# A change to a kernel

A Trainium2 kernel in raw Bass. Each change is traced through the code before it is run; then its result is given, and at the end why.

## The inputs

From the reference program:

~~~python
kernel_name = 'mk_xattn_seq_d4_seqx_r4_3291c4'
~~~

The reference program's inputs, by name, type and shape:

~~~text
x: float32 [16, 128, 256]
ctx_768: float32 [16, 128, 192]
mask_BxS2_if1: int32 [16, 128]
L0_xattn_ln1_g: float32 [256]
L0_xattn_ln1_b: float32 [256]
L0_xattn_a1_Wq: float32 [256, 1024]
L0_xattn_a1_Wk: float32 [256, 1024]
L0_xattn_a1_Wv: float32 [256, 1024]
L0_xattn_a1_Wo: float32 [1024, 256]
L0_xattn_a1_bo: float32 [256]
L0_xattn_ln2_g: float32 [256]
L0_xattn_ln2_b: float32 [256]
L0_xattn_a2_Wq: float32 [256, 1024]
L0_xattn_a2_Wk: float32 [192, 1024]
L0_xattn_a2_Wv: float32 [192, 1024]
L0_xattn_a2_Wo: float32 [1024, 256]
L0_xattn_a2_bo: float32 [256]
L0_xattn_ln3_g: float32 [256]
L0_xattn_ln3_b: float32 [256]
L0_xattn_ff_Wp: float32 [256, 2048]
L0_xattn_ff_bp: float32 [2048]
L0_xattn_ff_Wo: float32 [1024, 256]
L0_xattn_ff_bo: float32 [256]
L1_xattn_Wq: float32 [256, 2048]
L1_xattn_Wk: float32 [192, 2048]
L1_xattn_Wv: float32 [192, 2048]
L1_xattn_Wo: float32 [2048, 256]
L1_xattn_gamma: float32 [256]
L1_xattn_beta: float32 [256]
L2_xattn_Wq: float32 [256, 1024]
L2_xattn_Wk: float32 [192, 1024]
L2_xattn_Wv: float32 [192, 1024]
L2_xattn_Wo: float32 [1024, 256]
L2_xattn_bo: float32 [256]
L2_xattn_gamma: float32 [256]
L2_xattn_beta: float32 [256]
L3_xattn_Wq1: float32 [256, 1024]
L3_xattn_Wk1: float32 [256, 1024]
L3_xattn_Wv1: float32 [256, 1024]
L3_xattn_Wo1: float32 [1024, 256]
L3_xattn_bo1: float32 [256]
L3_xattn_Wq2: float32 [256, 1024]
L3_xattn_Wk2: float32 [192, 1024]
L3_xattn_Wv2: float32 [192, 1024]
L3_xattn_Wo2: float32 [1024, 256]
L3_xattn_bo2: float32 [256]
L3_xattn_Wp: float32 [256, 2048]
L3_xattn_bp: float32 [2048]
L3_xattn_W2: float32 [1024, 256]
L3_xattn_b2: float32 [256]
L3_xattn_g1: float32 [256]
L3_xattn_be1: float32 [256]
L3_xattn_g2: float32 [256]
L3_xattn_be2: float32 [256]
L3_xattn_g3: float32 [256]
L3_xattn_be3: float32 [256]
~~~

## The kernel

This version passes the check below. Parts that the changes do not touch are left out, as marked.

~~~python
from contextlib import ExitStack
import concourse.bass as bass
from concourse import mybir
ALU = mybir.AluOpType
ACT = mybir.ActivationFunctionType
F32 = mybir.dt.float32
F32R = mybir.dt.float32r
I32 = mybir.dt.int32
AX_X = mybir.AxisListType.X
P = 128
B = 16
D = 256
DC = 192
DB = DC - P
INNER = 1024
HD = 64
PAIRS = INNER // P
# ... lines 18 to 20 left out
GROUPS = B // 2
GT = 2 * P
# ... lines 23 to 25 left out
CH = 1024
SELF, CROSS, FF, L1 = "self", "cross", "ff", "l1"
KIND = [SELF, CROSS, FF, L1, CROSS, SELF, CROSS, FF]
LAST = len(KIND) - 1
L1PH = KIND.index(L1)
# ... lines 31 to 44 left out
BIASES = ["L0_xattn_a1_bo", "L0_xattn_a2_bo", "L0_xattn_ff_bo", None, "L2_xattn_bo",
          "L3_xattn_bo1", "L3_xattn_bo2", "L3_xattn_b2"]
HIDDEN_BIAS = {2: "L0_xattn_ff_bp", 7: "L3_xattn_bp"}
Q_SCALE = [HD ** -0.5, HD ** -0.5, None, None, 1.0, HD ** -0.5, HD ** -0.5, None]
# ... lines 49 to 52 left out
A_CHUNKS = [{SELF: 6, CROSS: 6, FF: 4, L1: 0}[k] for k in KIND]
B_CHUNKS = [{SELF: 2, CROSS: 2, FF: 2, L1: 0}[k] for k in KIND]
def before(counts, ph):
    return sum(counts[:ph])
def attends(ph):
    return ph <= LAST and KIND[ph] in (SELF, CROSS)
LOOP = 2
# ... lines 60 to 62 left out
    after = later(ph, g, left, 1)
# ... lines 64 to 66 left out
        after = later(ph, g, left, 2)
# ... lines 68 to 70 left out
    after = later(ph, g, left, 1)
    return None if after[0] in (L1PH, LAST + 1) and left == 0 else after
# ... lines 73 to 88 left out
def opening_uses(ph):
    if attends(ph) and not (ph and attends(ph - 1)):
        return 12 + PREP_USES[KIND[ph]] + (PREP_USES[KIND[ph]] if ph == 0 else 0)
    return 12 if KIND[ph] == L1 else 0
G_BASE = []
# ... lines 94 to 117 left out
def build(nc, t, out):
    with ExitStack() as ctx:
        def sb(name, shape, dt=F32):
            return ctx.enter_context(nc.sbuf_tensor(name, shape, dt))
        def sem(name):
            return ctx.enter_context(nc.semaphore(name))
        X = sb("X", [P, B, D])
        XB = sb("XB", [P, 2, D])
        WAh, WAl = sb("WAh", [P, 6 * CH], F32R), sb("WAl", [P, 6 * CH], F32R)
        WBh, WBl = sb("WBh", [P, 2 * CH], F32R), sb("WBl", [P, 2 * CH], F32R)
        raw = sb("raw", [P, 8 * CH])
        big = sb("big", [P, 8 * CH])
# ... lines 130 to 137 left out
        ident = sb("ident", [P, P])
        bo_rows = sb("bo_rows", [P, 9, D])
# ... lines 140 to 145 left out
        sa, sc, rstd = sb("sa", [P, 3, 2]), sb("sc", [P, 2, 2]), sb("rstd", [P, 4, 2])
        pstats, pmeans, pve = sb("pstats", [P, 2, 6]), sb("pmeans", [P, 2]), sb("pve", [P, 2])
        psa, psc, prstd = sb("psa", [P, 3, 2]), sb("psc", [P, 2, 2]), sb("prstd", [P, 4, 2])
        Q = big[:, 0:2 * CH].rearrange("p (f n) -> p f n", f=PAIRS)
# ... lines 150 to 162 stand in the diff
        U_hi, U_lo = (Oh, WBh), (Ol, WBl)
        raw_q1 = raw[:, 0:4 * CH].rearrange("p (c n) -> p c n", c=2)
        raw_k1 = raw[:, 4 * CH:8 * CH].rearrange("p (c n) -> p c n", c=2)
        raw_v1 = big[:, 0:4 * CH].rearrange("p (c n) -> p c n", c=2)
        raw_o1 = big[:, 4 * CH:8 * CH].rearrange("p (c n) -> p c n", c=16)
        NA = 12 * P
        psS = [ctx.enter_context(nc.psum_tensor(f"psS{i}", [P, 512], F32)) for i in range(3)]
        psT = ctx.enter_context(nc.psum_tensor("psT", [P, 512], F32))
        psO = [ctx.enter_context(nc.psum_tensor(f"psO{i}", [P, 512], F32)) for i in range(2)]
        psG = [ctx.enter_context(nc.psum_tensor(f"psG{i}", [P, 512], F32)) for i in range(2)]
# ... lines 173 to 178 stand in the diff
        mask_loaded = sem("mask_loaded")
# ... lines 180 to 185 stand in the diff
        g_drained = [sem("g_drained0"), sem("g_drained1")]
        ln_step = sem("ln_step")
# ... lines 188 to 194 left out
        ones_ready = sem("ones_ready")
# ... lines 196 to 208 left out
        post_step = sem("post_step")
        post_done = sem("post_done")
        pre_turned, pre_q, pre_k = sem("pre_turned"), sem("pre_q"), sem("pre_k")
        pre_full, pre_hi, pre_lo = sem("pre_full"), sem("pre_hi"), sem("pre_lo")
        MOMENT_STEPS = 9 + 9
        LN_STEPS = 2 + MOMENT_STEPS
        POST_STEPS = 2 + MOMENT_STEPS + 4
        def rows_of(ph):
            w = [t[n] for n in WEIGHTS[ph]]
            if KIND[ph] == FF:
                yield raw[:, 0:4 * CH].rearrange("p (c n) -> p c n", c=2), w[0].rearrange("(c p) n -> p c n", p=P)
                yield raw[:, 6 * CH:8 * CH].rearrange("p (c n) -> p c n", c=8), w[1].rearrange("(c p) n -> p c n", p=P)
                return
            if KIND[ph] == L1:
                yield raw_q1, w[0].rearrange("(c p) n -> p c n", p=P)
                yield raw_k1[:, 0, :], w[1][0:P, :]
                yield raw_k1[0:DB, 1, :], w[1][P:DC, :]
                return
            yield raw[:, 0:2 * CH].rearrange("p (c n) -> p c n", c=2), w[0].rearrange("(c p) n -> p c n", p=P)
            for n in (1, 2):
                to = raw[:, 2 * n * CH:(2 * n + 2) * CH].rearrange("p (c n) -> p c n", c=2)
                if KIND[ph] == SELF:
                    yield to, w[n].rearrange("(c p) n -> p c n", p=P)
                else:
                    yield to[:, 0, :], w[n][0:P, :]
                    yield to[0:DB, 1, :], w[n][P:DC, :]
                    yield to[DB:P, 1, :], w[n][P:DC, :]
# ... lines 236 to 242 stand in the diff
            return before(B_CHUNKS, ph) + chunks
        def stacked(ph, c):
            return KIND[ph] == CROSS and c in (3, 5)
# ... lines 246 to 251 left out
        def product_parts(W, n):
            h, e = n % H1, n % 2
            ps = psG[n % 2]
            if n < H1:
                to = W[:, 0:2 * NA].rearrange("p (c n) -> p c n", c=2)
                of = ps[:, 0:2 * DC].rearrange("p (c n) -> p c n", c=2)
                return [(to[:, :, h * P:(h + 1) * P], of[:, :, 0:P]),
                        (to[:, :, CH + h * DB:CH + (h + 1) * DB], of[:, :, P:DC])]
            rows, at = slice(e * DB, (e + 1) * DB), 2 * NA + H1 * D + (h // 2) * D
            return [(W[:, 2 * NA + h * D:2 * NA + (h + 1) * D], ps[:, 0:D]),
                    (W[rows, at:at + D], ps[rows, D:2 * D])]
# ... lines 263 to 270 stand in the diff
        @block.sync
        def _(sp):
            def load_weights(ph):
                for to, src in rows_of(ph):
                    sp.dma_start(to, src).then_inc(raw_loaded, 16)
# ... lines 276 to 286 stand in the diff
            def body(ph, g, left):
                nxt = prepared(ph, g, left)
                if KIND[ph] == L1 and left:
                    load_context(ph, g + 1)
                elif nxt and KIND[nxt[0]] == CROSS:
                    load_context(*nxt)
                if ph == LAST:
                    for k in (0, 1):
                        sp.wait_ge(g_drained[k], halves_behind(ph, g))
                    sp.dma_start(out[bass.ds(2 * g, 2), :, :].rearrange("b p n -> p b n"),
# ... lines 297 to 303 stand in the diff
                    if KIND[ph] != L1:
                        sp.wait_ge(wa_split, wa_due(ph, A_CHUNKS[ph]))
                        sp.wait_ge(wb_split, wb_due(ph, B_CHUNKS[ph]))
                    load_weights(ph + 1)
                if ph + 1 == L1PH:
                    sp.wait_ge(g_full, uses_before(ph, 0))
                    sp.dma_start(raw_v1[:, 0, :], t["L1_xattn_Wv"][0:P, :]).then_inc(big_loaded, 16)
                    sp.dma_start(raw_v1[0:DB, 1, :], t["L1_xattn_Wv"][P:DC, :]).then_inc(big_loaded, 16)
                    sp.dma_start(raw_o1, t["L1_xattn_Wo"].rearrange("(c p) n -> p c n", p=P)).then_inc(big_loaded, 16)
                if attends(ph) and ph and not attends(ph - 1):
                    load_context(ph, 1)
                if ph == L1PH:
                    load_context(ph, 0)
                    sp.wait_ge(pre_turned, H1)
                    load_weights(ph + 1)
                    sp.wait_ge(pre_full, 2 * H1)
                    sp.dma_start(mask_row, t["mask_BxS2_if1"].rearrange("b n -> (b n)").unsqueeze(0)).then_inc(mask_loaded, 16)
                groups(sp, body, ph)
            sp.wait_ge(stored, 16 * GROUPS)
        @block.gpsimd
        def _(pool):
            pool.memset(ident[:, :], 0.0).then_inc(ident_ready, 1)
# ... lines 326 to 336 stand in the diff
                p4 = Pr[:, i % 4, :].rearrange("p (h n) -> p h n", h=4)
                pool.tensor_tensor(p4, p4, rsum[:, i % 4, :].unsqueeze(2).to_broadcast([P, 4, P]),
                                   ALU.mult).then_inc(p_ready, 1)
            def body(ph, g, left):
                if KIND[ph] != L1:
                    for k in (0, 1):
                        pool.wait_ge(g_drained[k], halves_before(ph, g))
                    if ph == L1PH + 1:
                        pool.wait_ge(post_done, B)
# ... lines 346 to 370 stand in the diff
            act.dma_start(norm_cols[:, :, :, :], t["norm_columns"]).then_inc(params_loaded, 16)
            act.dma_start(hid_cols[:, :, :], t["hidden_bias_columns"]).then_inc(params_loaded, 16)
            act.dma_start(bo_rows[:, :, :], t["bias_rows"].partition_broadcast(P)).then_inc(params_loaded, 16)
            def round_chunk(ph, c):
                if stacked(ph, c):
                    act.activation(WAl[0:DB, chunk(c)], raw[0:DB, chunk(c)], ACT.Copy, scale=0.0)
                    act.activation(WAl[DB:P, chunk(c)], raw[DB:P, chunk(c)], ACT.Copy).then_inc(wa_rounded, 1)
                else:
                    act.activation(WAh[:, chunk(c)], raw[:, chunk(c)], ACT.Copy).then_inc(wa_rounded, 1)
            def turn_x_batch(ph, b, use, k):
                ps = psG[k]
                act.wait_ge(g_full, use + 1)
                if KIND[ph] == L1:
                    act.activation(hTh[:, :, b * P:(b + 1) * P], ps[:, 0:GT].rearrange("p (c n) -> p c n", c=2),
                                   ACT.Copy).then_inc(x_turned, 1)
                    return
                for c in range(2):
                    ins = act.activation(hTh[:, c, b * P:(b + 1) * P], ps[:, c * P:(c + 1) * P], ACT.Identity,
                                         scale=norm_cols[:, ph, 0, c:c + 1], bias=norm_cols[:, ph, 1, c:c + 1])
# ... lines 390 to 410 left out
                ins.then_inc(exp_done, 1)
            def round_o(ph, g, o):
# ... lines 413 to 422 stand in the diff
                    rows = slice(e * HD, (e + 1) * HD)
                    ins = act.activation(K[rows, 2 * u:2 * u + 2, :, e, :],
                                         psG[1][rows, :].rearrange("p (f b n) -> p f b n", f=2, b=2), ACT.Copy)
                ins.then_inc(g_drained[1], 1)
            def drain_v(ph, half, use):
# ... lines 428 to 440 stand in the diff
                exps(ph, g, 0, psS[0])
                exps(ph, g, 1, psS[1])
                if proj:
                    drain_q(proj[0], 0, ub)
# ... lines 445 to 450 stand in the diff
                        drain_k(i // 2 if i == 6 else 1, ub + i + 1)
                    if i in (2, 4, 6):
                        round_o(ph, g, i // 2 - 1)
                    if proj and i == 7:
                        drain_v(proj[0], 0, ub + 9)
                    if left == 0 and i + 4 < A_CHUNKS[ph + 1]:
                        if i == 0:
                            act.wait_ge(g_full, uses_before(ph, g))
                        round_chunk(ph + 1, i + 4)
                    if left == 1 and i >= 6:
                        if i == 6:
                            act.wait_ge(raw_loaded, raw_due(ph + 1))
                            act.wait_ge(g_full, ub + 8)
# ... lines 464 to 474 left out
            def mlp(ph, g, left):
# ... lines 476 to 483 left out
                def round_hidden(m):
                    act.wait_ge(hidden_done, gh_due(ph, g, m + 1))
                    act.activation(Oh[:, m * GT:(m + 1) * GT], Uf[:, m % 4, :], ACT.Copy).then_inc(gh_done, 1)
# ... lines 487 to 492 stand in the diff
                    turn_x(*nxt, (ub, 0))
            def reassociated(ph, g, left):
                nxt, ub, qb = prepared(ph, g, left), uses_before(ph, g), quads_before(ph, g)
                at = l1_order(left).index
                def round_u(i):
# ... lines 498 to 500 left out
                    act.activation(U[:, CH + j * GT:CH + (j + 1) * GT], psO[1][:, 0:GT], ACT.Copy).then_inc(o_rounded, 1)
                exps(ph, g, 0, psS[0])
                exps(ph, g, 1, psS[1])
                exps(ph, g, 2, psS[2])
# ... lines 505 to 516 stand in the diff
                    drain_t(3, ub + at("T3"), 0)
                    turn_c(ph, (ub + at("C0"), 1))
# ... lines 519 to 521 left out
                    turn_x(*nxt, (ub + at("X0"), 0))
                if left == 0:
# ... lines 524 to 531 stand in the diff
                act.activation(TT[:, 2 * u:2 * u + 2, :], psG[k][:, :].rearrange("p (m n) -> p m n", m=2),
                               ACT.Copy, scale=D1 ** -0.5).then_inc(g_drained[k], 1)
            def round_product(n):
                h, e = n % H1, n % 2
                act.wait_ge(pre_full, n + 1)
                for to, of in product_parts(WAh, n):
# ... lines 538 to 545 stand in the diff
                    turn_x(0, 0, (0, 0))
            for ph in range(len(KIND)):
                if KIND[ph] == L1:
                    act.wait_ge(g_full, G_BASE[ph] - opening_uses(ph))
                    for n in range(2 * H1):
                        h, s = n % H1, n % 2
                        if n < H1:
# ... lines 553 to 555 left out
                            act.activation(Pr[:, 2 * s, :], psS[s][:, :], ACT.Copy).then_inc(pre_q, 1)
# ... lines 557 to 559 left out
                    turn_x(ph, 0, (G_BASE[ph] - 12, 0))
                    turn_c(ph, (G_BASE[ph] - 10, 0))
# ... lines 562 to 573 stand in the diff
                    turn_x(ph, 1, (G_BASE[ph] - prep, 0))
                    if KIND[ph] == CROSS:
                        turn_c(ph, (G_BASE[ph] - 2, 0))
                groups(act, bodies[KIND[ph]], ph)
        @block.vector
        def _(dve):
            def moments_part(step, done, st, m, y, a, c, e, n):
                if n == 0:
                    dve.wait_ge(step, done)
                    dve.tensor_tensor(a[:, 0, :], st[:, :, 1], st[:, :, 4], ALU.add).then_inc(step, 1)
                    dve.tensor_tensor(a[:, 1, :], st[:, :, 1], st[:, :, 4], ALU.subtract).then_inc(step, 1)
                    dve.tensor_tensor(a[:, 2, :], st[:, :, 2], st[:, :, 5], ALU.add).then_inc(step, 1)
                elif n == 1:
                    dve.wait_ge(step, done + 3)
                    dve.tensor_scalar(m, a[:, 0, :], 0.5, None, ALU.mult).then_inc(step, 1)
                    dve.scalar_tensor_tensor(c[:, 0, :], a[:, 1, :], 0.25, a[:, 1, :], ALU.mult, ALU.mult).then_inc(step, 1)
                    dve.tensor_scalar(c[:, 1, :], a[:, 2, :], 1.0 / D, EPS, ALU.mult, ALU.add).then_inc(step, 1)
                elif n == 2:
                    dve.wait_ge(step, done + 6)
                    dve.tensor_tensor(e, c[:, 0, :], c[:, 1, :], ALU.add).then_inc(step, 1)
                elif n == 3:
                    dve.wait_ge(step, done + 7)
                    dve.tensor_scalar(a[:, 0, :].bitcast(I32), e.bitcast(I32), 1, None, ALU.logical_shift_right).then_inc(step, 1)
                elif n == 4:
                    dve.wait_ge(step, done + 8)
                    dve.tensor_scalar(y[:, 0, :].bitcast(I32), a[:, 0, :].bitcast(I32), -1.0, MAGIC, ALU.mult, ALU.add).then_inc(step, 1)
                else:
                    k, at = divmod(n - 5, 3)
                    dve.wait_ge(step, done + 4 + n)
                    if at == 0:
                        dve.tensor_tensor(a[:, 0, :], y[:, k, :], y[:, k, :], ALU.mult).then_inc(step, 1)
                    elif at == 1:
                        dve.scalar_tensor_tensor(c[:, 0, :], a[:, 0, :], -0.5, e, ALU.mult, ALU.mult).then_inc(step, 1)
                    else:
                        dve.scalar_tensor_tensor(y[:, k + 1, :], c[:, 0, :], 1.5, y[:, k, :], ALU.add, ALU.mult).then_inc(step, 1)
            NORM_PARTS = 16
            def norm_part(ph, g, n):
                done = LN_STEPS * norms_before(ph, g)
                if KIND[ph] == L1:
                    if n == 0:
                        for b in range(2):
                            dve.tensor_copy(Z[:, b:b + 1, :], X[:, bass.ds(2 * g + b, 1), :]).then_inc(z_ready, 1)
                elif n == 0:
                    for b in range(2):
                        dve.bn_stats(stats[:, b, :], X[:, bass.ds(2 * g + b, 1), :].rearrange("p b n -> p (b n)")).then_inc(ln_step, 1)
                elif n < NORM_PARTS - 1:
                    moments_part(ln_step, done + 2, stats, means[:, :], rstd, sa, sc, ve[:, :], n - 1)
                else:
                    dve.wait_ge(ln_step, done + LN_STEPS)
                    for b in range(2):
                        dve.tensor_scalar(Z[:, b:b + 1, :], X[:, bass.ds(2 * g + b, 1), :], means[:, b:b + 1], rstd[:, 3, b:b + 1],
                                          ALU.subtract, ALU.mult).then_inc(z_ready, 1)
            def normalise_tokens(ph, g):
                for n in range(NORM_PARTS):
                    norm_part(ph, g, n)
            def turn_x_batch(ph, g, b, use, k):
                r, done = 2 * (GROUPS * ph + g), 4 * norms_before(ph, g)
# ... lines 631 to 643 left out
            def turn_c_batch(ph, g, b, use, k):
                ps, cols = psG[k], slice(b * P, (b + 1) * P)
                dve.wait_ge(g_full, use + 1)
                dve.wait_ge(c_turned, 2 * context_preps_before(ph, g) + b + 1)
                if KIND[ph] == L1:
                    dve.tensor_copy(cB[0:DB, b, 0, :], ps[0:DB, P:2 * P])
                    dve.tensor_copy(cB[DB:P, b, 1, :], ps[DB:P, P:2 * P]).then_inc(g_drained[k], 1)
                else:
                    dve.tensor_tensor(cTl[:, :, cols], ps[:, 0:GT].rearrange("p (c n) -> p c n", c=2),
                                      cTh[:, :, cols].bitcast(F32), ALU.subtract).then_inc(g_drained[k], 1)
            def turn_x(ph, g, first):
                for b in range(2):
                    turn_x_batch(ph, g, b, first[0] + b, (first[1] + b) % 2)
            def turn_c(ph, g, first):
# ... lines 658 to 664 stand in the diff
                dve.reduce_max(negmax[:, i % 4, :], scores, AX_X, negate=True).then_inc(max_ready, 1)
# ... lines 666 to 674 left out
            def low_o(ph, g, o):
                dve.wait_ge(o_rounded, o_before(ph, g) + o + 1)
                dve.tensor_tensor(o_parts(Ol, o), psO[o % 2][:, :].rearrange("p (b n) -> p b n", b=2),
                                  o_parts(Oh, o).bitcast(F32), ALU.subtract).then_inc(o_drained, 1)
            def residual(ph, g, b, use, k):
                dve.wait_ge(g_full, use + 1)
                dve.wait_ge(xb_ready, norms_before(ph, g) + 1)
                dve.tensor_tensor(X[:, bass.ds(2 * g + b, 1), :], psO[b][:, 0:D].unsqueeze(1), XB[:, b:b + 1, :],
                                  ALU.add).then_inc(g_drained[k], 1)
            def own_writes(ph, g):
                for k in (0, 1):
# ... lines 686 to 707 stand in the diff
                own_writes(ph, g)
                score_maxima(ph, g, 0)
                score_maxima(ph, g, 1)
                for i in range(8):
# ... lines 712 to 717 left out
                    if proj and i in (0, 4):
                        drain_k(i // 2, ub + i + 1)
# ... lines 720 to 754 left out
            def reassociated(ph, g, left):
# ... lines 756 to 765 left out
                def add_stream(b):
                    use = at(f"M{b}")
                    k = use % 2
                    dve.wait_ge(g_full, ub + use + 1)
                    dve.tensor_tensor(R1[:, b:b + 1, :], psG[k][:, 0:D].unsqueeze(1), X[:, bass.ds(2 * g + b, 1), :],
# ... lines 771 to 795 stand in the diff
                reciprocals(ph, g, 0)
# ... lines 797 to 803 left out
                if left == 0:
                    dve.wait_ge(post_done, B - 2)
# ... lines 806 to 821 left out
                    turn_c(*nxt, (ub + at("C0"), 1))
# ... lines 823 to 829 stand in the diff
            def low_product(n):
                dve.wait_ge(pre_hi, n + 1)
                for (to, of), (hi, _) in zip(product_parts(WAl, n), product_parts(WAh, n)):
                    ins = dve.tensor_tensor(to, of, hi.bitcast(F32), ALU.subtract)
                ins.then_inc(pre_lo, 1)
            def low_chunk(ph, c):
                dve.wait_ge(wa_rounded, wa_due(ph, c + 1))
                to, off = (WAh, WAl) if stacked(ph, c) else (WAl, WAh)
# ... lines 838 to 852 stand in the diff
            dve.wait_ge(x_rest_loaded, 16)
            for ph in range(len(KIND)):
                if KIND[ph] == L1:
                    own_writes_before_l1 = G_BASE[ph] - opening_uses(ph)
                    for k in (0, 1):
                        dve.wait_ge(g_drained[k], own_writes_before_l1 // 2)
                    normalise_tokens(ph, 0)
                    for n in range(2 * H1):
# ... lines 861 to 864 left out
                        dve.tensor_copy(Pr[:, 2 * s + 1, 0:2 * DC], psO[s][:, 0:2 * DC]).then_inc(pre_k, 1)
# ... lines 866 to 873 stand in the diff
                    write_mask(0)
# ... lines 875 to 893 stand in the diff
            def three(ps, lh, ll, rh, rl, start, stop):
# ... lines 895 to 897 left out
            def bank_free(ph, g, k):
                pe.wait_ge(g_drained[k % 2], halves_before(ph, g) + k // 2)
            def turn_x_batch(ph, g, b, k, free):
                free(k)
                pe.wait_ge(z_ready, 2 * (GROUPS * ph + g) + b + 1)
                for c in range(2):
                    ins = pe.transpose(psG[k % 2][:, c * P:(c + 1) * P], Z[:, b, c * P:(c + 1) * P], ident[:, :])
                ins.then_inc(g_full, 1)
            def turn_c_batch(ph, g, b, k, free):
# ... lines 907 to 911 left out
                ins.then_inc(g_full, 1)
# ... lines 913 to 918 left out
            def turn_probabilities(ph, g, i):
# ... lines 920 to 922 left out
                    pe.wait_ge(pt_ready, qb + i)
# ... lines 924 to 932 stand in the diff
                    ps = psG[k % 2][:, (f % 2) * GT:(f % 2 + 1) * GT]
                    for c in range(2):
                        cols = slice((c0 + c) * CH + f * P, (c0 + c) * CH + (f + 1) * P)
                        if context and c == 1:
                            pe.matmul(ps, WAh[:, cols], cTh[:, 1, :], start=False, stop=False)
                            ins = pe.matmul(ps, WAh[:, cols], cTl[:, 1, :], start=False, stop=True)
                        else:
                            h, l = (cTh, cTl) if context else (hTh, hTl)
                            ins = three(ps, WAh[:, cols], WAl[:, cols], h[:, c, :], l[:, c, :], c == 0, c == 1)
                ins.then_inc(g_full, 1)
            def values(ph, b, half, k, free):
                cross = KIND[ph] == CROSS
                ps, tok = psG[k % 2][:, :], slice(b * P, (b + 1) * P)
                pe.wait_ge(wa_split, wa_due(ph, 6))
# ... lines 947 to 956 left out
            def attention(ph, g, left):
                proj, nxt = projected(ph, g, left), prepared(ph, g, left)
# ... lines 959 to 985 left out
                def merge(b):
                    pe.wait_ge(wb_split, wb_due(ph, B_CHUNKS[ph]))
                    pe.wait_ge(o_drained, ob + 4)
                    for f in range(PAIRS):
                        o = slice(b * CH + f * P, b * CH + (f + 1) * P)
                        w = slice(f * D, (f + 1) * D)
                        ins = three(psO[b][:, 0:D], Oh[:, o], Ol[:, o], WBh[:, w], WBl[:, w], f == 0, f == PAIRS - 1)
                    ins.then_inc(g_full, 1)
                scores(0)
# ... lines 995 to 1006 stand in the diff
                        values(proj[0], 1, 0, 9, free)
# ... lines 1008 to 1178 left out
            pe.wait_ge(ident_ready, 2)
            turn_x(0, 0, 0, lambda k: None)
            for ph in range(len(KIND)):
                if KIND[ph] == L1:
                    first = (G_BASE[ph] - opening_uses(ph)) // 2
                    for k in (0, 1):
                        pe.wait_ge(g_drained[k], first)
# ... lines 1186 to 1188 left out
                    def free(k):
                        pe.wait_ge(g_drained[k % 2], first + k // 2)
                    turn_c(ph, 0, 2, free)
                    free(3)
# ... lines 1193 to 1209 stand in the diff
                    if KIND[ph] == CROSS:
                        turn_c(ph, 1, 14, free)
                groups(pe, bodies[KIND[ph]], ph)
def kernel(**inputs):
# ... lines 1214 to 1222 left out
    rows = BIASES[:L1PH] + ["L1_xattn_gamma"] + BIASES[L1PH + 1:] + ["L1_xattn_beta"]
# ... lines 1224 to 1233 left out
~~~

## The check

Each version is built for the chip and then run in the instruction-level simulator with its race detector on. The run must end, and the outputs must be finite and agree with the reference within bounds. A version can fail by a data race, a semaphore race, a deadlock, NaN or inf, wrong values, a read of memory that it has not written, or a refusal by the build. The simulator fills memory that was never written with NaN and refuses most reads of bytes that still belong to an earlier tile.

## Change 1, to the kernel above

~~~diff
--- before.py
+++ after.py
@@ -150,13 +150,13 @@
         K = big[:, 2 * CH:6 * CH].rearrange("p (f b e n) -> p f b e n", f=PAIRS, b=2, e=2)
         V = big[:, 6 * CH:8 * CH].rearrange("p (b n) -> p b n", b=2)
         GE, Uf = Pr[:, :, 0:GT], Pr[:, :, GT:2 * GT]
-        TT = big[:, 0:12 * GT].rearrange("p (m n) -> p m n", m=12)
-        cA = big[:, 12 * GT:13 * GT]
-        cB = big[:, 13 * GT:15 * GT].rearrange("p (b e n) -> p b e n", b=2, e=2)
-        cU = big[:, 15 * GT:17 * GT].rearrange("p (b n) -> p b n", b=2)
-        R1 = big[:, 17 * GT:19 * GT].rearrange("p (b n) -> p b n", b=2)
-        R2 = big[:, 19 * GT:21 * GT].rearrange("p (b n) -> p b n", b=2)
-        R3 = big[:, 21 * GT:23 * GT].rearrange("p (b n) -> p b n", b=2)
+        TT = big[:, 8 * GT:20 * GT].rearrange("p (m n) -> p m n", m=12)
+        cA = big[:, 20 * GT:21 * GT]
+        cB = big[:, 21 * GT:23 * GT].rearrange("p (b e n) -> p b e n", b=2, e=2)
+        cU = big[:, 0:2 * GT].rearrange("p (b n) -> p b n", b=2)
+        R1 = big[:, 2 * GT:4 * GT].rearrange("p (b n) -> p b n", b=2)
+        R2 = big[:, 4 * GT:6 * GT].rearrange("p (b n) -> p b n", b=2)
+        R3 = big[:, 6 * GT:8 * GT].rearrange("p (b n) -> p b n", b=2)
         mask_row = big[0:1, 24 * GT:24 * GT + B * P].bitcast(I32)
         mask_added = WBh[0:1, 12 * P:12 * P + GT]
         ones_row = sb("ones_row", [1, P], F32R)
@@ -173,6 +173,7 @@
         hidden_ps = psS + [psT]
         x_loaded = sem("x_loaded")
         params_loaded = sem("params_loaded")
+        first_loaded = [sem(f"first_loaded_{w}") for w in "qkvo"]
         raw_loaded = sem("raw_loaded")
         big_loaded = sem("big_loaded")
         context_loaded = sem("context_loaded")
@@ -180,6 +181,7 @@
         stored = sem("stored")
         ident_ready = sem("ident_ready")
         k_zeroed = sem("k_zeroed")
+        cb_zeroed = sem("cb_zeroed")
         wa_rounded, wa_split = sem("wa_rounded"), sem("wa_split")
         wb_rounded, wb_split = sem("wb_rounded"), sem("wb_split")
         g_full = sem("g_full")
@@ -236,7 +238,7 @@
             yield raw[:, 6 * CH:8 * CH].rearrange("p (c n) -> p c n", c=8), w[3].rearrange("(c p) n -> p c n", p=P)
         RAW_DMAS = [{SELF: 4, CROSS: 8, FF: 2, L1: 3}[k] for k in KIND]
         def raw_due(ph):
-            return 16 * before(RAW_DMAS, ph + 1)
+            return 16 * (before(RAW_DMAS, ph + 1) - RAW_DMAS[0])
         def wa_due(ph, chunks):
             return before(A_CHUNKS, ph) + chunks
         def wb_due(ph, chunks):
@@ -263,8 +265,11 @@
         block = ctx.enter_context(nc.Block())
         def chunk(c):
             return slice(c * CH, (c + 1) * CH)
+        def opens(g):
+            return isinstance(g, int) and g == 0
         def groups(eng, body, ph):
-            with eng.Fori(0, GROUPS - 2) as g:
+            body(ph, 0, LOOP)
+            with eng.Fori(1, GROUPS - 2) as g:
                 body(ph, g, LOOP)
             body(ph, GROUPS - 2, 1)
             body(ph, GROUPS - 1, 0)
@@ -276,11 +281,11 @@
             def load_context(ph, g):
                 n = context_preps_before(ph, g)
                 src = t["ctx_768"][bass.ds(2 * g, 2), :, :].rearrange("b p n -> p b n")
-                if ph == L1PH and not (isinstance(g, int) and g == 0):
+                if ph == L1PH and not opens(g):
                     sp.wait_ge(cu_copied, g)
-                elif ph > 1 or not isinstance(g, int) or g > 0:
+                elif ph > 1 or not opens(g):
                     sp.wait_ge(c_turned, 2 * n)
-                if ph == L1PH + 1 and isinstance(g, int) and g == 0:
+                if ph == L1PH + 1 and opens(g):
                     sp.wait_ge(cu_copied, GROUPS)
                 sp.dma_start(cRaw[:, :, 0:DC], src).then_inc(context_loaded, 16)
                 sp.dma_start(cRaw[:, :, DC:2 * P], src[:, :, P:DC]).then_inc(context_loaded, 16)
@@ -297,7 +302,8 @@
                                  X[:, bass.ds(2 * g, 2), :]).then_inc(stored, 16)
             xs = t["x"].rearrange("b p n -> p b n")
             sp.dma_start(X[:, 0:2, :], xs[:, 0:2, :]).then_inc(x_loaded, 16)
-            load_weights(0)
+            for (to, src), loaded in zip(rows_of(0), first_loaded):
+                sp.dma_start(to, src).then_inc(loaded, 16)
             sp.dma_start(X[:, 2:B, :], xs[:, 2:B, :]).then_inc(x_rest_loaded, 16)
             for ph in range(len(KIND)):
                 if ph < LAST and ph + 1 != L1PH + 1:
@@ -326,11 +332,18 @@
             pool.wait_ge(ident_ready, 1)
             pool.affine_select(out=ident[:, :], in_=ident[:, :], compare_op=ALU.not_equal, fill=1.0, base=0,
                                pattern=[[-1, P]], channel_multiplier=1).then_inc(ident_ready, 1)
+            def zero_k():
+                pool.memset(big[:, 2 * CH:6 * CH], 0.0).then_inc(k_zeroed, 1)
+            zero_k()
             def low_part(ph, c):
                 pool.wait_ge(wa_rounded, wa_due(ph, c + 1))
                 to, off = (WAh, WAl) if stacked(ph, c) else (WAl, WAh)
                 pool.tensor_tensor(to[:, chunk(c)], raw[:, chunk(c)], off[:, chunk(c)].bitcast(F32),
                                    ALU.subtract).then_inc(wa_split, 1)
+            def low_b(ph, c):
+                pool.wait_ge(wb_rounded, wb_due(ph, c + 1))
+                pool.tensor_tensor(WBl[:, chunk(c)], raw[:, chunk(6 + c)], WBh[:, chunk(c)].bitcast(F32),
+                                   ALU.subtract).then_inc(wb_split, 1)
             def normalise(ph, g, i):
                 qb = quads_before(ph, g)
                 pool.wait_ge(rsum_ready, qb + i + 1)
@@ -346,25 +359,34 @@
                     pool.tensor_tensor(XB[:, :, :], X[:, bass.ds(2 * g, 2), :],
                                        bo_rows[:, ph:ph + 1, :].to_broadcast([P, 2, D]), ALU.add).then_inc(xb_ready, 1)
                 if KIND[ph] == FF:
+                    if opens(g):
+                        low_b(ph, 0)
+                        low_b(ph, 1)
                     for m in range(8):
                         pool.wait_ge(gh_done, gh_due(ph, g, m + 1))
                         pool.tensor_tensor(Ol[:, m * GT:(m + 1) * GT], Uf[:, m % 4, :],
                                            Oh[:, m * GT:(m + 1) * GT].bitcast(F32), ALU.subtract).then_inc(gl_done, 1)
                 for i in range(QUADS[ph]):
                     normalise(ph, g, i)
+                    if opens(g) and attends(ph) and i in (3, 5):
+                        low_b(ph, (i - 3) // 2)
                     if left == 0 and attends(ph) and i + 4 < A_CHUNKS[ph + 1]:
                         low_part(ph + 1, i + 4)
                 if left == 1 and attends(ph):
                     for c in range(4):
                         low_part(ph + 1, c)
+                if left == 0 and KIND[ph] == L1:
+                    for c in range(3):
+                        low_part(ph + 1, c)
+                    zero_k()
             pool.wait_ge(params_loaded, 16 * PARAMS)
             pool.wait_ge(x_loaded, 16)
             pool.wait_ge(x_rest_loaded, 16)
             for ph in range(len(KIND)):
-                for c in range(B_CHUNKS[ph]):
-                    pool.wait_ge(wb_rounded, wb_due(ph, c + 1))
-                    pool.tensor_tensor(WBl[:, chunk(c)], raw[:, chunk(6 + c)], WBh[:, chunk(c)].bitcast(F32),
-                                       ALU.subtract).then_inc(wb_split, 1)
+                if ph == 0:
+                    for c in (4, 5):
+                        pool.wait_ge(wa_split, c)
+                        low_part(ph, c)
                 groups(pool, body, ph)
         @block.scalar
         def _(act):
@@ -413,10 +435,13 @@
                 act.wait_ge(pv_done, quads_before(ph, g) + 2 * o + 2)
                 act.activation(o_parts(Oh, o), psO[o % 2][:, :].rearrange("p (b n) -> p b n", b=2),
                                ACT.Copy).then_inc(o_rounded, 1)
-            def drain_q(ph, u, use):
+            def drain_q(ph, u, use, k=0):
                 act.wait_ge(g_full, use + 1)
-                act.activation(Q[:, 2 * u:2 * u + 2, :], psG[0][:, :].rearrange("p (f n) -> p f n", f=2),
-                               ACT.Copy, scale=Q_SCALE[ph]).then_inc(g_drained[0], 1)
+                act.activation(Q[:, 2 * u:2 * u + 2, :], psG[k][:, :].rearrange("p (f n) -> p f n", f=2),
+                               ACT.Copy, scale=Q_SCALE[ph]).then_inc(g_drained[k], 1)
+            def round_b(ph, c):
+                act.wait_ge(first_loaded[3] if ph == 0 else raw_loaded, 16 if ph == 0 else raw_due(ph))
+                act.activation(WBh[:, chunk(c)], raw[:, chunk(6 + c)], ACT.Copy).then_inc(wb_rounded, 1)
             def drain_k(u, use):
                 act.wait_ge(g_full, use + 1)
                 for e in range(2):
@@ -428,13 +453,14 @@
                 act.wait_ge(g_full, use + 1)
                 act.activation(V[:, 1, half * 512:(half + 1) * 512], psG[1][:, :], ACT.Copy,
                                scale=V_SCALE[ph]).then_inc(g_drained[1], 1)
-            def project(ph, first):
+            def project(ph, use):
                 for u in range(4):
-                    drain_q(ph, u, first + 2 * u)
-                    if u % 2:
-                        drain_k(u, first + 2 * u + 1)
-                drain_v(ph, 0, first + 9)
-                drain_v(ph, 1, first + 11)
+                    drain_q(ph, u, use + u, u % 2)
+                act.wait_ge(k_zeroed, 1 if ph == 0 else 2)
+                drain_k(1, use + 5)
+                drain_k(3, use + 7)
+                drain_v(ph, 0, use + 9)
+                drain_v(ph, 1, use + 11)
             def attention(ph, g, left):
                 ub, proj, nxt = uses_before(ph, g), projected(ph, g, left), prepared(ph, g, left)
                 p0 = 12 if proj else 0
@@ -445,6 +471,8 @@
                 for i in range(8):
                     if i + 2 < 8:
                         exps(ph, g, i + 2, psS[(i + 2) % 3])
+                    if opens(g) and i in (1, 3):
+                        round_b(ph, i // 2)
                     if proj and i in (1, 3, 5):
                         drain_q(proj[0], (i + 1) // 2, ub + i + 1)
                     if proj and i in (2, 6):
@@ -487,6 +515,8 @@
                 gate(0)
                 for m in range(1, 8):
                     gate(m)
+                    if opens(g) and m in (1, 2):
+                        round_b(ph, m - 1)
                     round_hidden(m - 1)
                 round_hidden(7)
                 if nxt:
@@ -505,12 +535,19 @@
                 if left:
                     drain_t(0, ub + at("T0"), 0)
                 exps(ph, g, 3, psS[0])
+                if left == 0:
+                    act.wait_ge(raw_loaded, raw_due(ph + 1))
+                    round_chunk(ph + 1, 0)
                 round_u(0)
+                if left == 0:
+                    round_chunk(ph + 1, 1)
                 if left:
                     drain_t(1, ub + at("T1"), 1)
                 round_u(1)
                 if left:
                     drain_t(2, ub + at("T2"), 0)
+                if left == 0:
+                    round_chunk(ph + 1, 2)
                 round_u(2)
                 round_u(3)
                 if left:
@@ -524,8 +561,7 @@
                     turn_x(*nxt, (ub + at("X0"), 1))
                     turn_c(nxt[0], (ub + at("C0"), 1))
                     act.wait_ge(g_full, G_BASE[ph + 1] - opening_uses(ph + 1))
-                    act.wait_ge(raw_loaded, raw_due(ph + 1))
-                    for c in range(A_CHUNKS[ph + 1]):
+                    for c in range(3, A_CHUNKS[ph + 1]):
                         round_chunk(ph + 1, c)
             def drain_t(u, use, k):
                 act.wait_ge(g_full, use + 1)
@@ -538,8 +574,8 @@
                     ins = act.activation(to, of, ACT.Copy)
                 ins.then_inc(pre_hi, 1)
             bodies = {SELF: attention, CROSS: attention, FF: mlp, L1: reassociated}
-            act.wait_ge(raw_loaded, raw_due(0))
             for c in range(A_CHUNKS[0]):
+                act.wait_ge(first_loaded[c // 2], 16)
                 round_chunk(0, c)
                 if c == 1:
                     act.wait_ge(params_loaded, 16 * PARAMS)
@@ -562,12 +598,6 @@
                     for u in range(6):
                         drain_t(u, G_BASE[ph] - 8 + u, u % 2)
                     turn_x(ph, 1, (G_BASE[ph] - 2, 0))
-                for c in range(B_CHUNKS[ph]):
-                    if c == 0:
-                        act.wait_ge(raw_loaded, raw_due(ph))
-                        if ph > 0:
-                            act.wait_ge(g_full, G_BASE[ph] - opening_uses(ph))
-                    act.activation(WBh[:, chunk(c)], raw[:, chunk(6 + c)], ACT.Copy).then_inc(wb_rounded, 1)
                 if attends(ph) and opening_uses(ph):
                     prep = PREP_USES[KIND[ph]]
                     project(ph, G_BASE[ph] - prep - 12)
@@ -658,7 +688,7 @@
                 for b in range(2):
                     turn_c_batch(ph, g, b, first[0] + b, (first[1] + b) % 2)
                 if KIND[ph] == L1:
-                    if not (isinstance(g, int) and g == 0):
+                    if not opens(g):
                         dve.wait_ge(pv_done, quads_before(ph, g))
                     dve.tensor_copy(cU[:, :, 0:DC], cRaw[:, :, 0:DC]).then_inc(cu_copied, 1)
             def maxima(ph, g, i, scores):
@@ -686,22 +716,31 @@
                     dve.wait_ge(g_drained[k], halves_before(ph, g))
                 if ph == L1PH + 1:
                     dve.wait_ge(post_done, B)
-            def drain_k(u, use):
+            def drain_k(u, use, k=1):
                 dve.wait_ge(g_full, use + 1)
                 for e in range(2):
                     rows = slice(e * HD, (e + 1) * HD)
                     ins = dve.tensor_copy(K[rows, 2 * u:2 * u + 2, :, e, :],
-                                          psG[1][rows, :].rearrange("p (f b n) -> p f b n", f=2, b=2))
-                ins.then_inc(g_drained[1], 1)
+                                          psG[k][rows, :].rearrange("p (f b n) -> p f b n", f=2, b=2))
+                ins.then_inc(g_drained[k], 1)
             def drain_v(ph, half, use):
                 dve.wait_ge(g_full, use + 1)
                 dve.tensor_scalar(V[:, 0, half * 512:(half + 1) * 512], psG[0][:, :], V_SCALE[ph], None,
                                   ALU.mult).then_inc(g_drained[0], 1)
-            def project(ph, first):
-                drain_k(0, first + 1)
-                drain_k(2, first + 5)
-                drain_v(ph, 0, first + 8)
-                drain_v(ph, 1, first + 10)
+            def project(ph, use):
+                dve.wait_ge(k_zeroed, 1 if ph == 0 else 2)
+                for n in range(0, 5):
+                    norm_part(ph, 1, n)
+                drain_k(0, use + 4, 0)
+                for n in range(5, 8):
+                    norm_part(ph, 1, n)
+                drain_k(2, use + 6, 0)
+                for n in range(8, 11):
+                    norm_part(ph, 1, n)
+                drain_v(ph, 0, use + 8)
+                for n in range(11, NORM_PARTS):
+                    norm_part(ph, 1, n)
+                drain_v(ph, 1, use + 10)
             def attention(ph, g, left):
                 ub, proj, nxt = uses_before(ph, g), projected(ph, g, left), prepared(ph, g, left)
                 p0 = 12 if proj else 0
@@ -771,25 +810,9 @@
                                       ALU.add).then_inc(g_drained[k], 1)
                     dve.wait_ge(g_drained[k], halves_before(ph, g) + use // 2 + 1)
                     dve.bn_stats(pstats[:, b, :], R1[:, b, :]).then_inc(post_step, 1)
-                def post_norm():
-                    done = POST_STEPS * g
-                    for n in range(14):
-                        moments_part(post_step, done + 2, pstats, pmeans[:, :], prstd, psa, psc, pve[:, :], n)
-                    done = done + 2 + MOMENT_STEPS
-                    dve.wait_ge(post_step, done)
-                    for b in range(2):
-                        dve.tensor_scalar(R2[:, b, :], R1[:, b, :], pmeans[:, b:b + 1], prstd[:, 3, b:b + 1],
-                                          ALU.subtract, ALU.mult).then_inc(post_step, 1)
-                    for b in range(2):
-                        dve.wait_ge(post_step, done + 1 + b)
-                        dve.tensor_tensor(R3[:, b, :], R2[:, b, :], bo_rows[:, L1PH, :], ALU.mult).then_inc(post_step, 1)
-                    for b in range(2):
-                        dve.wait_ge(post_step, done + 3 + b)
-                        dve.tensor_tensor(X[:, bass.ds(2 * g + b, 1), :], R3[:, b:b + 1, :], bo_rows[:, 8:9, :],
-                                          ALU.add).then_inc(post_done, 1)
-                def norms(first, last):
+                def norms(start, end):
                     if nxt:
-                        for n in range(first, last):
+                        for n in range(start, end):
                             norm_part(*nxt, n)
                 score_maxima(ph, g, 0)
                 score_maxima(ph, g, 1)
@@ -823,7 +846,24 @@
                 add_stream(1)
                 if left >= 2:
                     turn_x(*nxt, (ub + at("X0"), 0))
-                post_norm()
+                if left:
+                    post_norm(g)
+            def post_norm(g):
+                done = POST_STEPS * g
+                for n in range(14):
+                    moments_part(post_step, done + 2, pstats, pmeans[:, :], prstd, psa, psc, pve[:, :], n)
+                done = done + 2 + MOMENT_STEPS
+                dve.wait_ge(post_step, done)
+                for b in range(2):
+                    dve.tensor_scalar(R2[:, b, :], R1[:, b, :], pmeans[:, b:b + 1], prstd[:, 3, b:b + 1],
+                                      ALU.subtract, ALU.mult).then_inc(post_step, 1)
+                for b in range(2):
+                    dve.wait_ge(post_step, done + 1 + b)
+                    dve.tensor_tensor(R3[:, b, :], R2[:, b, :], bo_rows[:, L1PH, :], ALU.mult).then_inc(post_step, 1)
+                for b in range(2):
+                    dve.wait_ge(post_step, done + 3 + b)
+                    dve.tensor_tensor(X[:, bass.ds(2 * g + b, 1), :], R3[:, b:b + 1, :], bo_rows[:, 8:9, :],
+                                      ALU.add).then_inc(post_done, 1)
             def write_mask(g):
                 dve.tensor_scalar(mask_added, mask_row[:, bass.ds(g * GT, GT)], 0, NEG, ALU.is_equal,
                                   ALU.mult).then_inc(mask_ready, 1)
@@ -838,15 +878,9 @@
                 dve.tensor_tensor(to[:, chunk(c)], raw[:, chunk(c)], off[:, chunk(c)].bitcast(F32),
                                   ALU.subtract).then_inc(wa_split, 1)
             bodies = {SELF: attention, CROSS: attention, FF: mlp, L1: reassociated}
-            def zero_k():
-                dve.memset(K[0:HD, :, :, 1, :], 0.0).then_inc(k_zeroed, 1)
-                dve.memset(K[HD:P, :, :, 0, :], 0.0).then_inc(k_zeroed, 1)
-            zero_k()
-            dve.wait_ge(k_zeroed, 2)
-            dve.tensor_scalar(ones_row[:, :], K[0:1, 0, 0, 1, :], 0.0, 1.0, ALU.mult, ALU.add).then_inc(ones_ready, 1)
             dve.wait_ge(x_loaded, 16)
             normalise_tokens(0, 0)
-            for c in range(A_CHUNKS[0]):
+            for c in range(4):
                 low_chunk(0, c)
                 if c == 1:
                     turn_x(0, 0, (0, 0))
@@ -866,8 +900,10 @@
                         if n >= 1:
                             low_product(n - 1)
                     low_product(2 * H1 - 1)
-                    dve.memset(cB[0:DB, :, 1, :], 0.0).then_inc(k_zeroed, 1)
-                    dve.memset(cB[DB:P, :, 0, :], 0.0).then_inc(k_zeroed, 1)
+                    dve.memset(cB[0:DB, :, 1, :], 0.0).then_inc(cb_zeroed, 1)
+                    dve.memset(cB[DB:P, :, 0, :], 0.0).then_inc(cb_zeroed, 1)
+                    dve.wait_ge(ident_ready, 2)
+                    dve.tensor_scalar(ones_row[:, :], ident[0:1, :], 0.0, 1.0, ALU.mult, ALU.add).then_inc(ones_ready, 1)
                     turn_x(ph, 0, (G_BASE[ph] - 12, 0))
                     turn_c(ph, 0, (G_BASE[ph] - 10, 0))
                     dve.wait_ge(mask_loaded, 16)
@@ -875,19 +911,17 @@
                     normalise_tokens(ph, 1)
                     turn_x(ph, 1, (G_BASE[ph] - 2, 0))
                 if ph == L1PH + 1:
-                    for c in range(A_CHUNKS[ph]):
+                    dve.wait_ge(wa_split, wa_due(ph, 3))
+                    for c in range(3, A_CHUNKS[ph]):
                         low_chunk(ph, c)
-                    dve.wait_ge(post_done, B)
-                    zero_k()
                 if attends(ph) and opening_uses(ph):
                     prep = PREP_USES[KIND[ph]]
-                    if ph:
-                        dve.wait_ge(post_done, B)
                     project(ph, G_BASE[ph] - prep - 12)
-                    normalise_tokens(ph, 1)
                     turn_x(ph, 1, (G_BASE[ph] - prep, 0))
                     if KIND[ph] == CROSS:
                         turn_c(ph, 1, (G_BASE[ph] - 2, 0))
+                    if ph == L1PH + 1:
+                        post_norm(GROUPS - 1)
                 groups(dve, bodies[KIND[ph]], ph)
         @block.tensor
         def _(pe):
@@ -924,9 +958,9 @@
                 for h in range(4):
                     ins = pe.transpose(psT[:, h * P:(h + 1) * P], Pr[:, i % 4, h * P:(h + 1) * P], ident[:, :])
                 ins.then_inc(t_full, 1)
-            def project(ph, u, k, free):
-                context = KIND[ph] == CROSS and k % 2 == 1
-                c0 = 2 * (k % 2)
+            def project(ph, u, k, free, keys):
+                context = KIND[ph] == CROSS and keys
+                c0 = 2 * keys
                 pe.wait_ge(wa_split, wa_due(ph, c0 + 2))
                 free(k)
                 for f in (2 * u, 2 * u + 1):
@@ -995,12 +1029,12 @@
                 scores(1)
                 if proj:
                     pe.wait_ge(g_drained[1], hb)
-                    project(proj[0], 0, 0, free)
+                    project(proj[0], 0, 0, free, False)
                 for i in range(8):
                     if i + 2 < 8:
                         scores(i + 2)
                     if proj and i < 7:
-                        project(proj[0], (i + 1) // 2, i + 1, free)
+                        project(proj[0], (i + 1) // 2, i + 1, free, i % 2 == 0)
                     if proj and i == 6:
                         values(proj[0], 0, 0, 8, free)
                     if proj and i == 7:
@@ -1193,17 +1227,17 @@
                     for u in range(6):
                         stream_by_a(u, 4 + u, free)
                     turn_x(ph, 1, 10, free)
-                    pe.wait_ge(k_zeroed, 4)
+                    pe.wait_ge(cb_zeroed, 2)
                     pe.wait_ge(ones_ready, 1)
                 if ph in (0, L1PH + 1):
-                    pe.wait_ge(k_zeroed, 2 if ph == 0 else 6)
+                    pe.wait_ge(k_zeroed, 1 if ph == 0 else 2)
                 if attends(ph) and opening_uses(ph):
                     first = (G_BASE[ph] - PREP_USES[KIND[ph]] - 12) // 2
                     def free(k):
                         pe.wait_ge(g_drained[k % 2], first + k // 2)
                     free(1)
                     for k in range(8):
-                        project(ph, k // 2, k, free)
+                        project(ph, k % 4, k, free, k >= 4)
                     for k in range(8, 12):
                         values(ph, k % 2, (k - 8) // 2, k, free)
                     turn_x(ph, 1, 12, free)
~~~

### Trace

1. Hunks, in order.
 - `big` aliases: TT, cA, cB, cU, R1, R2, R3 move.
 - New semaphores `first_loaded` and `cb_zeroed`; `raw_due` drops phase 0's DMAs.
 - `opens`; `groups` peels trip 0.
 - sync: phase 0 weights go on four semaphores.
 - pool: takes K zeroing, `low_b`, phase 0 chunks 4 and 5, and phase 4 chunks 0-2.
 - act: `round_b` moves into the bodies; `project` takes Q first over both psG banks; L1's last group rounds chunks 0-2 early.
 - vector: `project` interleaves norms; the last `post_norm` moves into phase 4's opening; the `post_done` waits and DVE zeroing go; `ones_row` comes from ident.
 - PE: new counts, and `project` takes a `keys` flag.

2. New ranges in float columns of `big`, GT = 256, CH = 1024: cU 0:512, R1 512:1024, R2 1024:1536, R3 1536:2048, TT 2048:5120, cA 5120:5376, cB 5376:5888, mask_row 6144:8192. They are disjoint from each other. Against attention's names: Q is 0:2048, K is 2048:6144, V is 6144:8192. So cU, R1, R2 and R3 lie exactly on Q; TT, cA and cB lie in K.

3. Does `raw_loaded` still count? Phase 0's four DMAs now raise `first_loaded[0..3]`, and `raw_due(1)` = 16·(4+8−4) = 128 for eight DMAs. `round_chunk(0, c)` waits `first_loaded[c // 2]`, and `round_b` at phase 0 waits index 3, the Wo load. This closes.

4. Does the pool's `zero_k` at L1's end hit live TT, cA or cB? It runs after `normalise` of the last quad, which waits `rsum_ready`; that follows the exps and so the score matmuls. The memset covers 2048:6144 and leaves R1 and cU alone. PE waits `k_zeroed` 2, as do both `project` functions before their K drains. Closed by the `rsum_ready` chain.

5. Does the cB memset hit raw_o1 (4096:8192) while it is still read? It follows `low_product(2 * H1 - 1)`, which waits `pre_hi` at the last product, and that waits `pre_full`. All products are then done. Closed.

6. WBh rewritten by `round_b` while the previous phase's merge reads it? In group 0, at i = 1, ACT has passed `exps(ph, 0, 3)`. The scores for it were issued on PE after the previous merge, and the Trainium skill states that matmuls complete in program order. Closed. `low_b(ph, 0)` on pool sits after normalise 3 and waits `wb_rounded`, which ACT raises at i = 1; no cycle shows in the printed lines.

7. Phase 0 split: DVE makes low chunks 0-3, pool waits `wa_split` 4 then 5 and makes 4 and 5. In phase 4 pool makes 0-2 and DVE waits `wa_due(ph, 3)` before 3. Increments stay in sequence. `ones_row` reads ident after `ident_ready` 2, which is initialised data. Closes.

8. The last `post_norm`. In L1's last group `if left: post_norm(g)` skips g = 7. `add_stream(1)` is the last printed DVE work of that group: it writes R1 by tensor_tensor with `then_inc(g_drained[k], 1)`, waits that, then `dve.bn_stats(pstats[:, b, :], R1[:, b, :]).then_inc(post_step, 1)`. R1 must survive until phase 4's `post_norm(GROUPS - 1)`, whose R2 instruction reads `R1[:, b, :]`. That call now comes after `project`, `turn_x` and `turn_c`. Who writes 512:1024 in between?

9. Phase 4 is CROSS after L1, so `opening_uses` is nonzero and ACT runs `project(ph, use)`: `drain_q(ph, u, use + u, u % 2)` for u = 0..3. Q has f = 8, n = 256, so u = 1 writes f = 2, 3, columns 512:1024: all of R1. u = 2 and 3 write R2 and R3's columns.

10. Does anything hold that drain until `post_norm`? ACT waits only `g_full`, use+2. PE's `project` k = 1 waits `wa_due(ph, 2)` (chunks 0 and 1, pool's work), `k_zeroed` 2 (pool) and `free(1)`, that is `g_drained[1]` at `first`. Those drains include `add_stream`'s own increments, but not `bn_stats` behind them, which raises only `post_step`. The printed ACT and PE openings name neither `post_step` nor `post_done`; the removed `dve.wait_ge(post_done, B)` lines stood in DVE's queue.

11. First consequence: `bn_stats` of b = 1 reads R1 columns 768:1024 on DVE. `drain_q(u=1)` writes 512:1024 on ACT. The chain to ACT starts at `add_stream`'s increment, before `bn_stats`. DVE's next increments in phase 4 include `wa_split` for chunks 3-5, z_ready of group 1 and K drains; PE needs none of them for k = 0 or 1, since `keys` is False there. So the read and the write have no semaphore between them. In time the read probably comes first, since two projects of matmuls lie between, but that is no ordering.

12. Second consequence: the read inside `post_norm`. PE's k = 3 waits `g_drained[1]` at first+1, which is `drain_q(u=1)`. DVE's `drain_k(0, use + 4, 0)` waits `g_full` of k = 4. Hence the drain completes before `post_norm` on every schedule, ordered, and R1 then holds Q. If `post_norm` then runs, X of group 7 becomes wrong. R2 and R3 would then overwrite Q pairs 4 to 7 before the score maxima of group 0 let PE reach those pairs, so the scores of phase 4 group 0 would be wrong too. `own_writes` waiting `post_done` B merely orders this damage.

13. Could hidden lines save it? The ACT opening is printed from `turn_c` through `project`. Lines 562-573 stand in the diff, whose block has no wait on `post_done`. The Q alias is printed unchanged as context.

14. Weighing. R1 on Q is a certain fault. Damaged values would be seen only at the final comparison, if the run reached it. Before that the race detector meets `bn_stats` reading R1 against ACT's Q drain with no ordering, also independent of schedule in the semaphore graph. The forecast is a data race first, unless the detector counts only accesses that overlap in time.

Verdict before the run: it fails with a data race (chance of passing: 4 in 100).

### Result

The version failed with a data race.

~~~text
RaceCondition: Single-core race (core 0)
WRITE(big) without proper synchronization with prior op READ(big) which is DVE instruction #1869, but this WRITE is only synchronized with DVE instructions through #1868.
Prior Instruction I-6208 : DVE BNStats wait:S[g_drained1]>=202 out=[dt.float32@pstats_set+6:[[12, 128], [1, 6]]] in=[dt.float32@big_set+768:[[8192, 128], [1, 256]]]  update:S[post_step]++1
Current Instruction I-2519 : ACT Activation wait:S[g_full]>=406 out=[dt.float32@big_set+512:[[8192, 128], [1, 512]]] in=[dt.float32@psG1_set:[[512, 128], [1, 512]], 0, 1, 0] func=ActivationFunctionType.Copy  update:S[g_drained1]++1
~~~

## Trying a fix

Steps 11 and 12 found it: DVE `BNStats` #1869 reads `big` at 768, which ACT's Q drain at 512 overwrites. All three R names need storage outside Q; `XB`, idle in L1, lasts until pool's `post_done` wait. Phase 4's context load must also precede its `wb_split` wait.

~~~diff
--- before.py
+++ after.py
@@ -155,7 +155,7 @@
         cB = big[:, 21 * GT:23 * GT].rearrange("p (b e n) -> p b e n", b=2, e=2)
         cU = big[:, 0:2 * GT].rearrange("p (b n) -> p b n", b=2)
-        R1 = big[:, 2 * GT:4 * GT].rearrange("p (b n) -> p b n", b=2)
-        R2 = big[:, 4 * GT:6 * GT].rearrange("p (b n) -> p b n", b=2)
-        R3 = big[:, 6 * GT:8 * GT].rearrange("p (b n) -> p b n", b=2)
+        R1 = XB[:, :, :]
+        R2 = XB[:, :, :]
+        R3 = XB[:, :, :]
         mask_row = big[0:1, 24 * GT:24 * GT + B * P].bitcast(I32)
         mask_added = WBh[0:1, 12 * P:12 * P + GT]
@@ -307,4 +307,6 @@
             sp.dma_start(X[:, 2:B, :], xs[:, 2:B, :]).then_inc(x_rest_loaded, 16)
             for ph in range(len(KIND)):
+                if attends(ph) and ph and not attends(ph - 1):
+                    load_context(ph, 1)
                 if ph < LAST and ph + 1 != L1PH + 1:
                     if KIND[ph] != L1:
@@ -317,6 +319,4 @@
                     sp.dma_start(raw_v1[0:DB, 1, :], t["L1_xattn_Wv"][P:DC, :]).then_inc(big_loaded, 16)
                     sp.dma_start(raw_o1, t["L1_xattn_Wo"].rearrange("(c p) n -> p c n", p=P)).then_inc(big_loaded, 16)
-                if attends(ph) and ph and not attends(ph - 1):
-                    load_context(ph, 1)
                 if ph == L1PH:
                     load_context(ph, 0)
~~~

The Q drains no longer touch the residual rows, and the in-place steps of `post_norm` are separated by `post_step` waits. Pool rewrites `XB` only after `post_done` reaches B. Moving `load_context(ph, 1)` ahead breaks a cycle: sync would await `wb_split` from group 0, which follows the opening that needs this context. Left-out uses of `XB` in L1, or another ordering fault elsewhere in this large change, remain the risk. Chance of passing: 77 in 100.

The patched version passed the check.

The pass confirms that the combined patch clears the reported race; the patched version was not run on a chip. It cures the fault: `R1`, `R2` and `R3` leave Q, and the deferred `post_norm` stays. They now share `XB`, so pool's first `XB` write of phase 4 relies on its `post_done` wait. That `XB` is idle in L1, and that the opening awaits the moved context load, rest partly on left-out lines; no run tested either hunk alone.

## Why change 1 failed

The deciding rule is the message's: a write must be synchronized with the prior read, and an increment raised before that read does not order it.

Before the change R1 was columns 4352:4864, in K. `post_norm` finished inside the group, and DVE waited `post_done` before `zero_k`, whose `k_zeroed` gated PE.

The second repair concerns a wait cycle, which no run showed. Sync issues in program order. At phase 4 the failing version waits for `wb_split` before `load_context(ph, 1)`, but the change moved `round_b` and `low_b` into group 0, which ACT and PE reach only after the opening's `turn_c` for group 1. A wait must not stand ahead of work that its own increments need. That `turn_c` waits for this load is likely, since its wait is left out.

A chip would be harmed too: by the wait cycle above it would likely hang ahead of the deferred `post_norm`; without the cycle, by the code's semaphores the u = 1 drain completes before the deferred `post_norm` reads R1, so X of group 7 would be normalised from Q values. Neither outcome was run.

The trace in hindsight. Step 11 decided the case by naming the pair of accesses and the increment that falls before the read. The message settles the doubt in step 14: the checker objects to missing ordering and stops there.

Step 12's R1 half recounts: PE's k = 3 waits `g_drained[1]` at first+1, and `drain_k(0, use + 4, 0)` follows k = 4. Its claim about Q pairs 4 to 7 and the score maxima rests on left-out score lines and is a guess. Step 4 also leans on the unprinted increment of `rsum_ready`.

Step 6 looked for a cycle around `low_b` but did not follow `wb_split` into the sync queue, where phase 4's wait stands ahead of the context load. The wrong values of step 12 were not run; the patched version lacks that fault, since R1, R2 and R3 no longer share bytes with Q.

To carry over. When a tail of work is deferred past the next phase's opening and its scratch is re-aliased in the same change, list every buffer the tail still reads and check which engine rewrites those columns, and whether its wait covers the last reader rather than an increment one instruction earlier. When work moves later, also check every queue that waits for it ahead of something the moved work needs.
